# A change to a kernel

A Trainium2 kernel in raw Bass for eight cores. Each change is traced through the code before it is run; then its result is given, and at the end why.

## The inputs

The reference program's inputs, by name, type and shape, before any split over the cores:

~~~text
x: float32 [2, 2048, 512]
ctx_1024: float32 [2, 77, 512]
mask_BxS2_if1: int32 [2, 77]
L0_attn_W_q: float32 [512, 512]
L0_attn_W_k: float32 [512, 512]
L0_attn_W_v: float32 [512, 512]
L0_xattn_Wq: float32 [512, 512]
L0_xattn_Wk: float32 [512, 512]
L0_xattn_Wv: float32 [512, 512]
L0_xattn_Wo: float32 [512, 512]
L0_ffn_w1: float32 [2048, 512]
L0_ffn_b1: float32 [2048]
L0_ffn_w2: float32 [512, 2048]
L0_ffn_b2: float32 [512]
L1_attn_W_q: float32 [512, 512]
L1_attn_W_k: float32 [512, 512]
L1_attn_W_v: float32 [512, 512]
L1_attn_W_o: float32 [512, 512]
L1_attn_beta_param: float32 [16]
L1_xattn_w_sim: float32 [1536]
L1_xattn_b_sim: float32 [1]
L1_xattn_W_qv: float32 [2048, 512]
L1_xattn_b_qv: float32 [512]
L1_ffn_ln_scale: float32 [512]
L1_ffn_ln_bias: float32 [512]
L1_ffn_attn_w: float32 [512, 512]
L1_ffn_attn_b: float32 [512]
L1_ffn_gate_w: float32 [8, 512]
L1_ffn_w1: float32 [8, 512, 2048]
L1_ffn_b1: float32 [8, 2048]
L1_ffn_w2: float32 [8, 2048, 512]
L1_ffn_b2: float32 [8, 512]
L1_ffn_next_w: float32 [512, 512]
L1_ffn_next_b: float32 [512]
~~~

## The kernel

This version passes the check below. Parts that the changes do not touch are left out, as marked.

~~~python
from contextlib import ExitStack
import concourse.bass as bass
from concourse import mybir
F32 = mybir.dt.float32
BF16 = mybir.dt.bfloat16
I32 = mybir.dt.int32
ALU = mybir.AluOpType
ACT = mybir.ActivationFunctionType
AX_X = mybir.AxisListType.X
P = 128
B = 2
CORES = 8
PARTS = CORES // B
S = 2048
D = 512
DC = D // P
TB = S // P
OWN = TB // PARTS
LN_EPS = 1e-5
K = 77
H = 16
DK = D // H
HC = P // DK
# ... lines 24 to 30 left out
def run_stages(eng, stages, n=TB):
    for i in range(n + max(lag for lag, _ in stages)):
        for lag, stage in stages:
            if 0 <= i - lag < n:
                stage(i - lag, (i - lag) % 2)
# ... lines 36 to 63 left out
def l0_attention(nc, d, x, own, store, q_hat, gf, x0, ffn, ffn_raw, ffn_in, ident, ones, minus_half, consts):
    with ExitStack() as ctx:
# ... lines 66 to 92 left out
        ps = ph.banks()
        psT, psG = ps[:, 0], ps[:, 7]
# ... lines 95 to 141 left out
        def _(pool):
# ... lines 143 to 149 left out
            def layernorm_scale(t, p):
                reached(pool, mv_ready, t)
                freed(pool, rstd_ready, t)
                carry_wait(nc, pool, consts)
                nc.gpsimd.tensor_scalar(var_eps[:, p:p + 1], mv[:, p, 1:2], LN_EPS, None, ALU.add).then_inc(var_ready, 1)
                reached(pool, var_ready, t)
                nc.gpsimd.tensor_tensor(rstd[:, p:p + 1], var_eps[:, p:p + 1], minus_half[:, 0:1],
                                        ALU.pow).then_inc(rstd_ready, 1)
# ... lines 158 to 173 left out
        def _(dve):
            def normalise(t, p):
                dve.wait_ge(x_in[p], t // 2 * 16 + 16)
                nc.vector.bn_stats(stats[:, p, :], x[:, t]).then_inc(stats_done, 1)
                reached(dve, stats_done, t)
                carry_wait(nc, dve, consts)
                nc.vector.bn_aggr(mv[:, p, :], stats[:, p, :]).then_inc(mv_ready, 1)
                reached(dve, rstd_ready, t)
                freed(dve, xnT_psum, t)
                nc.vector.tensor_scalar(xn[:, p, :], x[:, t], mv[:, p, 0:1], rstd[:, p:p + 1],
                                        ALU.subtract, ALU.mult).then_inc(xn_ready, 1)
# ... lines 185 to 301 left out
        self.bias = ph.sb("bias", [P, 2, K], BF16)
# ... lines 303 to 313 left out
def l0_cross_attention(nc, d, x, q_hat, gf, x0, ffn, ident, identb, ones, minus_half, eps, consts):
    with ExitStack() as ctx:
# ... lines 316 to 327 left out
        ntop = ph.sb("ntop", [P, 2, H])
# ... lines 329 to 335 left out
        mean = ph.sb("mean", [P, 2])
# ... lines 337 to 342 left out
        ps = ph.banks()
        psT, psQ, psV, psY = ps[:, 0], ps[:, 1], ps[:, 6], ps[:, 7]
        psS = lambda j: ps[:, 2 + j % 2, 0:HC * K].rearrange("t (n k) -> t n k", n=HC)
        psW = psY[:, 0:2]
        psP = lambda g: ps[0:K, 4 + g % 2]
# ... lines 348 to 366 left out
        def _(pool):
# ... lines 368 to 370 left out
            def layernorm_scale(t, p):
                reached(pool, mv_ready, t)
                freed(pool, xn_ready, t)
                nc.gpsimd.tensor_tensor(var_eps[:, p:p + 1], mv[:, p, 1:2], eps[:], ALU.add).then_inc(var_ready, 1)
                reached(pool, var_ready, t)
                nc.gpsimd.tensor_tensor(rstd[:, p:p + 1], var_eps[:, p:p + 1], minus_half[:, 0:1],
                                        ALU.pow).then_inc(rstd_ready, 1)
# ... lines 378 to 388 left out
        def _(dve):
            def statistics(t, p):
                reached(dve, moved_ready, t)
                nc.vector.tensor_tensor(x[:, t], x[:, t], moved[:, p], ALU.add).then_inc(x_moved, 1)
                reached(dve, x_moved, t)
                carry_wait(nc, dve, consts)
                nc.vector.bn_stats(stats[:, p, :], x[:, t]).then_inc(stats_done, 1)
                reached(dve, stats_done, t)
                freed(dve, xn_ready, t)
                carry_wait(nc, dve, consts)
                nc.vector.bn_aggr(mv[:, p, :], stats[:, p, :]).then_inc(mv_ready, 1)
            def normalise(t, p):
                reached(dve, rstd_ready, t)
                freed(dve, xnT_psum, t)
                nc.vector.tensor_scalar(xn[:, p, :], x[:, t], mv[:, p, 0:1], rstd[:, p:p + 1],
                                        ALU.subtract, ALU.mult).then_inc(xn_ready, 1)
# ... lines 405 to 409 left out
            def tops(chunks):
                def stage(t, p):
                    for j in chunks:
                        reached(dve, scores, t, j + 1, DC)
                        freed(dve, exp_ready, t, j + 1, DC)
                        nc.vector.tensor_reduce(ntop[:, p, j * HC:(j + 1) * HC], psS(j), AX_X, ALU.max,
                                                negate=True).then_inc(top_ready, 1)
# ... lines 417 to 468 left out
            def peak(t, p):
                reached(dve, new_xn_ready, t)
                nc.vector.tensor_reduce(bound[:, p, 0:1], new_xn[:], AX_X, ALU.max,
                                        apply_absolute_value=True).then_inc(peak_ready, 1)
# ... lines 473 to 494 left out
        def _(act):
# ... lines 496 to 511 left out
            def high_xn(t, p):
                reached(act, xnT_psum, t)
                freed(act, qT_psum, t)
                nc.scalar.copy(xh[:, p].rearrange(flat), psT).then_inc(xh_ready, 1)
            def keep_pT(chunks):
                def stage(t, p):
                    for g in chunks:
# ... lines 519 to 523 left out
                        nc.scalar.copy(pT[:, g % 2].rearrange("k n t -> k (n t)"), psP(g)).then_inc(pT_ready, 1)
# ... lines 525 to 536 left out
            def integers(t, p):
                reached(act, rounded, t)
                nc.scalar.activation(ffn.early[:, t], new_xn[:], ACT.Copy, bias=-ROUND).then_inc(integers_ready, 1)
# ... lines 540 to 542 left out
        def _(pe):
# ... lines 544 to 558 left out
            def queries(t, p):
# ... lines 560 to 608 left out
            def weight_sum(t, p):
                if t == MEAN_AT:
                    pe.wait_ge(sum_ready, 1)
                    pe.wait_ge(x_added, MEAN_AT - 4)
                    nc.tensor.matmul(psW, ones[:], sum1[:], start=True, stop=True).then_inc(sum_psum, 1)
# ... lines 614 to 633 left out
def l0_ffn(nc, d, x, ffn, inf, attn_in, ident, identb, ones, minus_half, eps, consts):
    with ExitStack() as ctx:
# ... lines 636 to 639 left out
        ps = ph.banks()
# ... lines 641 to 656 left out
        psT = ps[:, 0, 0:D // 2].bitcast(BF16)
        psH = lambda n: ps[:, 1 + n]
# ... lines 659 to 733 left out
        def _(dve):
            def statistics(t, p):
                nc.vector.bn_stats(stats[:, p, :], x[:, t + EARLY]).then_inc(stats_done, 1)
# ... lines 737 to 741 left out
            def normalise(t, p):
                reached(dve, rs_own, t, 2, 6)
                freed(dve, qx_ready, t)
                nc.vector.tensor_scalar(xn[:, p, :], x[:, t + EARLY], mv[:, p, 0:1], rs[:, p, 1:2],
                                        ALU.subtract, ALU.mult).then_inc(xn_ready, 1)
            def top_x(t, p):
                reached(dve, xn_ready, t)
                freed(dve, ax_own, t, 1, 2)
                nc.vector.tensor_reduce(ax[:, p, 0:1], xn[:, p, :], AX_X, ALU.max,
                                        apply_absolute_value=True).then_inc(top_ready, 1)
# ... lines 752 to 757 left out
            def quantise(t, p):
                reached(dve, ax_own, t, 1, 2)
                nc.vector.reciprocal(ax[:, p, 2:3], ax[:, p, 1:2]).then_inc(ax_own, 1)
# ... lines 761 to 767 left out
            def bias(t, p):
# ... lines 769 to 787 left out
            def inverse_h(t, p):
                reached(dve, ah_own, t, 1, 2)
                nc.vector.reciprocal(ah[:, p, 2:3], ah[:, p, 1:2]).then_inc(ah_own, 1)
# ... lines 791 to 807 left out
        def _(act):
            def keep_qxT(t, p):
                reached(act, qxT_psum, t)
                freed(act, h_psum, t, 4, 4)
                nc.scalar.copy(qxT[:, p].rearrange("p c t -> p (c t)"), psT).then_inc(qxT_ready, 1)
# ... lines 813 to 820 left out
            def integers_of_x(t, p):
# ... lines 822 to 824 left out
                nc.scalar.activation(qx[:, p], xn[:, p], ACT.Copy, bias=-ROUND).then_inc(qx_ready, 1)
# ... lines 826 to 830 left out
            def scale_h(t, p):
                reached(act, kh_ready, t)
                nc.scalar.activation(hid[:, p], hid[:, p], ACT.Copy, scale=ah[:, p, 3:4], bias=ROUND).then_inc(h_rounded, 1)
# ... lines 834 to 893 left out
        self.norm = ph.sb("norm", [P, 2, DC])
        self.attn_bias = ph.sb("attn_bias", [P, DC])
# ... lines 896 to 899 left out
        self.ntop = ph.sb("ntop", [P, TB])
        self.parts = ph.sb("parts", [3 * 32, K], BF16)
        self.first_rows = ph.sb("first_rows", [3 * 32, P], BF16)
# ... lines 903 to 906 left out
        self.inner_bias = ph.sb("inner_bias", [P, DC])
        self.w2h, self.w2l = (ffn.first[:, n].rearrange("p (c n) -> p c n", c=DC) for n in range(2))
        self.raw_w, self.raw_inner = (inf.room(u).rearrange("p (c n) -> p c n", c=DC) for u in (6, 7))
# ... lines 910 to 915 left out
def l1_attention(nc, d, x, own, inf, late, ident, identb, ones, minus_half, eps, consts):
    with ExitStack() as ctx:
# ... lines 918 to 922 left out
        expo, relu = (inf.room(1)[:, n * 2 * D:(n + 1) * 2 * D].rearrange("p (w c s t) -> p w c s t", w=2, c=DC, s=2)
# ... lines 924 to 954 left out
        ps = ph.banks()
# ... lines 956 to 962 stand in the diff
        names = ("stats_done mv_ready rs_ready one_made mask_made xn_ready xnT_psum xh_ready xl_ready q_psum q_expo q_relu "
                 "q_read k_psum k_expo k_relu k_read v_psum v_ready sq_ready sk_ready skT_psum sk_kept readout "
                 "den_ready rden_ready beta_ready vprev_ready vd_ready fm_ready u_psum m_ready scores "
                 "top_ready shifted e_ready pair_ready inv_ready invr_ready pT_psum pT_ready pv mixed_ready "
                 "a_ready aT_psum ah_ready al_ready y_psum x_added beta_made picked_ready chosen").split()
        (stats_done, mv_ready, rs_ready, one_made, mask_made, xn_ready, xnT_psum, xh_ready, xl_ready, q_psum, q_expo, q_relu,
         q_read, k_psum, k_expo, k_relu, k_read, v_psum, v_ready, sq_ready, sk_ready, skT_psum, sk_kept, readout,
         den_ready, rden_ready, beta_ready, vprev_ready, vd_ready, fm_ready, u_psum, m_ready, scores,
         top_ready, shifted, e_ready, pair_ready, inv_ready, invr_ready, pT_psum, pT_ready, pv, mixed_ready,
# ... lines 972 to 985 left out
        def once(stage):
            return lambda t, p: stage() if t == 0 else None
        def finish(stage):
            return lambda t, p: stage() if t == TB - 1 else None
        def each(stage):
            return lambda t, p: stage(t) if t < DC else None
        @block.sync
        def _(sp):
# ... lines 994 to 996 left out
            sp.dma_start(late.norm[:], d["ln"]).then_inc(late.small_in, 16)
            sp.dma_start(late.attn_bias[:], d["b_f1a"]).then_inc(late.small_in, 16)
            sp.dma_start(late.raw_w, d["w_x1_2"]).then_inc(late.w2_in, 16)
            sp.dma_start(late.raw_inner, d["w_f1a"]).then_inc(late.inner_in, 16)
# ... lines 1001 to 1003 left out
        def _(pool):
# ... lines 1005 to 1011 left out
            def layernorm_scale(t, p):
                reached(pool, mv_ready, t)
                freed(pool, xn_ready, t)
                steps = [(rs[:, p, 0:1], mv[:, p, 1:2], eps[:], ALU.add),
                         (rs[:, p, 1:2], rs[:, p, 0:1], minus_half[:, 0:1], ALU.pow),
                         (rs[:, p, 2:3], mv[:, p, 0:1], rs[:, p, 1:2], ALU.mult),
                         (rs[:, p, 3:4], rs[:, p, 2:3], minus_one[:], ALU.mult)]
                for n, (to, a, b, op) in enumerate(steps):
                    if n:
                        reached(pool, rs_ready, t, n, 4)
                    nc.gpsimd.tensor_tensor(to, a, b, op).then_inc(rs_ready, 1)
# ... lines 1023 to 1053 left out
        def _(dve):
# ... lines 1055 to 1061 left out
            def common_row():
                crow, parts = late.crow, late.parts
                middle, last = slice(32, 64), slice(64, 96)
                nc.vector.memset(late.first_rows[:], 0.0).then_inc(late.rows_zero, 1)
                dve.wait_ge(late.rows_zero, 1)
                for n in range(3):
                    nc.vector.memset(late.first_rows[32 * n:32 * n + 1], 1.0).then_inc(late.rows_made, 1)
                dve.wait_ge(late.crow_psum, 1)
                nc.vector.tensor_scalar(crow[:], psRow, late.bsim[:], None, ALU.add).then_inc(late.crow_ready, 1)
                dve.wait_ge(late.crow_ready, 1)
                nc.vector.tensor_copy(parts[:], crow[0:96]).then_inc(late.crow_part, 1)
                dve.wait_ge(late.crow_part, 1)
                nc.vector.tensor_tensor(crow[middle], crow[middle], parts[middle], ALU.subtract).then_inc(late.crow_part, 1)
                nc.vector.tensor_tensor(crow[last], crow[last], parts[last], ALU.subtract).then_inc(late.crow_part, 1)
                dve.wait_ge(late.crow_part, 3)
                nc.vector.tensor_copy(parts[middle], crow[middle]).then_inc(late.crow_part, 1)
                nc.vector.tensor_copy(parts[last], crow[last]).then_inc(late.crow_part, 1)
                dve.wait_ge(late.crow_part, 5)
# ... lines 1080 to 1088 stand in the diff
                reached(dve, new_stats_done, t)
                freed(dve, new_rs_ready, t, 3, 4)
# ... lines 1091 to 1098 left out
            def sim_tops(t, p):
                reached(dve, sim_psum, t)
                nc.vector.tensor_reduce(late.ntop[:, t:t + 1], psSim, AX_X, ALU.max, negate=True).then_inc(sim_top, 1)
            def low_inner(c):
# ... lines 1103 to 1106 left out
            def statistics(t, p):
                nc.vector.bn_stats(stats[:, p, :], x[:, t]).then_inc(stats_done, 1)
                reached(dve, stats_done, t)
                freed(dve, rs_ready, t, 3, 4)
                carry_wait(nc, dve, consts)
                nc.vector.bn_aggr(mv[:, p, :], stats[:, p, :]).then_inc(mv_ready, 1)
# ... lines 1113 to 1135 left out
            def read_memory(s):
                def stage(t, p):
# ... lines 1138 to 1140 left out
                    nc.vector.tensor_scalar(flat_den, psM[:, :, :, DK], 1e-6, None, ALU.add).then_inc(den_ready, 1)
                    reached(dve, den_ready, t, s + 1, 2)
                    nc.vector.reciprocal(rden[:, s], den[:, s]).then_inc(rden_ready, 1)
# ... lines 1144 to 1158 left out
            def remember(s):
                def stage(t, p):
                    reached(dve, u_psum, t, s + 1, 2)
                    for g in range(HC):
                        r = slice(g * DK, (g + 1) * DK)
                        block = memory[r].rearrange("p c (g n) -> p c g n", g=HC)[:, :, g]
                        nc.vector.tensor_tensor(block, psM[r, :, g], block, ALU.add).then_inc(m_ready, 1)
                return stage
            def shift(t, p):
# ... lines 1168 to 1170 left out
                nc.vector.tensor_reduce(top[:, p], masked, AX_X, ALU.max).then_inc(top_ready, 1)
# ... lines 1172 to 1175 left out
            def combine(t, p):
                reached(dve, pv, t)
                nc.vector.reciprocal(inv[:, p].rearrange("p (r c n) -> p r c n", r=2, c=DC),
                                     psP[:, :, :, :, DK]).then_inc(inv_ready, 1)
# ... lines 1180 to 1189 left out
            def choose_last():
                k = OWN - 1
# ... lines 1192 to 1197 left out
                nc.vector.tensor_tensor(x[:, t], psB, x[:, t], ALU.add).then_inc(x_added, 1)
            run_stages(dve, [(4, shift), (3, read_memory(0)), (5, low_a), (6, finish(choose_last)), (6, new_statistics),
# ... lines 1200 to 1206 stand in the diff
            halves = "p (c s t) -> p c s t"
            def normalise(t, p):
                reached(act, rs_ready, t, 4, 4)
                freed(act, xnT_psum, t)
                nc.scalar.activation(xn[:, p, :], x[:, t], ACT.Identity, scale=rs[:, p, 1:2],
                                     bias=rs[:, p, 3:4]).then_inc(xn_ready, 1)
            def high_xn(t, p):
                reached(act, xnT_psum, t)
                freed(act, v_psum, t)
                nc.scalar.copy(xh[:, p].rearrange(flat), psT).then_inc(xh_ready, 1)
            def high_a(t, p):
                reached(act, aT_psum, t)
                freed(act, y_psum, t)
                nc.scalar.copy(ah[:, p].rearrange(flat), psT).then_inc(ah_ready, 1)
            def new_normalise(t, p):
                reached(act, new_rs_ready, t, 4, 4)
                reached(act, chosen, t)
                nc.scalar.activation(x[:, t], x[:, t], ACT.Identity, scale=new_rs[:, p, 1:2],
                                     bias=new_rs[:, p, 3:4]).then_inc(new_ready, 1)
# ... lines 1226 to 1229 left out
            def keep_sk(t, p):
                reached(act, skT_psum, t)
                freed(act, u_psum, t, 2, 2)
                nc.scalar.copy(sk[:, p], psT).then_inc(sk_kept, 1)
            def keep_pT(t, p):
                for g in range(2):
                    reached(act, pT_psum, t, g + 1, 2)
                    nc.scalar.copy(pT[:, g].rearrange(flat), psS[:, g * 512:(g + 1) * 512]).then_inc(pT_ready, 1)
            def keep_q(t, p):
# ... lines 1239 to 1241 left out
                nc.scalar.activation(expo[:, 0], view, ACT.Exp).then_inc(q_expo, 1)
# ... lines 1243 to 1245 left out
            def keep_k(t, p):
# ... lines 1247 to 1249 left out
                nc.scalar.activation(expo[:, 1], view, ACT.Exp).then_inc(k_expo, 1)
# ... lines 1251 to 1264 left out
            def exponentials(t, p):
                reached(act, shifted, t)
                nc.scalar.activation(score[:, p], score[:, p], ACT.Exp).then_inc(e_ready, 1)
# ... lines 1268 to 1270 left out
            def high_inner(c):
                act.wait_ge(late.inner_in, 16)
                nc.scalar.activation(late.inner_h[:, c], late.raw_inner[:, c], ACT.Copy,
                                     scale=late.norm[:, 0, c:c + 1]).then_inc(late.inner_high, 1)
# ... lines 1275 to 1280 left out
            nc.scalar.activation(rest[:].rearrange("p (r c n) -> p r c n", r=2, c=DC),
                                 beta[:].rearrange("p (c r n) -> p r c n", r=2, c=DC), ACT.Copy, scale=-1.0, bias=1.0).then_inc(beta_made, 1)
# ... lines 1283 to 1286 left out
        def _(pe):
            def turn_a(t, p):
# ... lines 1289 to 1294 left out
            def turn_xn(t, p):
                reached(pe, xn_ready, t)
                freed(pe, al_ready, t, back=4)
                freed(pe, sk_kept, t, back=2)
                freed(pe, xl_ready, t, back=1)
                for c in range(DC):
                    mm = nc.tensor.transpose(psT[:, c * P:(c + 1) * P], xn[:, p, c * P:(c + 1) * P], ident[:])
                mm.then_inc(xnT_psum, 1)
            def turn_sk(t, p):
                reached(pe, sk_ready, t)
                freed(pe, xl_ready, t, back=-1)
                freed(pe, al_ready, t, back=3)
                freed(pe, sk_kept, t, back=1)
                for c in range(DC):
                    mm = nc.tensor.transpose(psT[:, c * P:(c + 1) * P], skq[:, p, c, 1:3], ident[:])
                mm.then_inc(skT_psum, 1)
# ... lines 1311 to 1317 stand in the diff
                mm.then_inc(newT_psum, 1)
            def similarity(t, p):
# ... lines 1320 to 1324 left out
                nc.tensor.matmul(psSim, late.first_rows[:], late.parts[:], start=True, stop=False)
                for n, (s, w) in enumerate([(new_h, late.gh), (new_l, late.gh), (new_h, late.gl)]):
                    for c in range(DC):
                        mm = nc.tensor.matmul(psSim, s[:, p, c], w[:, c], start=False, stop=n == 2 and c == DC - 1)
                mm.then_inc(sim_psum, 1)
            def common_row():
                pe.wait_ge(late.wide_ready, DC)
# ... lines 1332 to 1345 stand in the diff
                    if s == 0:
                        freed(pe, m_ready, t, 2 * HC, 2 * HC, back=1)
                    else:
                        reached(pe, m_ready, t, HC, 2 * HC)
                    for c in range(DC):
                        mm = nc.tensor.matmul(psM[:, c].rearrange("p g n -> p (g n)"),
                                              skq[:, p, c, 2 * s:2 * s + 2], memory[:, c], start=True, stop=True)
                    mm.then_inc(readout, 1)
                return stage
            def sum_update(s):
                def stage(t, p):
                    r = rows[s]
                    reached(pe, sk_kept, t)
                    reached(pe, vd_ready, t, s + 1, 2)
                    reached(pe, fm_ready, t, s + 1, 2)
                    for h in range(H):
                        c, g = divmod(h, HC)
                        mm = nc.tensor.matmul(psM[g * DK:(g + 1) * DK, c, g], sk[r, p, h * DK:(h + 1) * DK],
                                              vd[r, p, h], start=True, stop=True)
                    mm.then_inc(u_psum, 1)
                return stage
# ... lines 1367 to 1382 left out
            def queries(t, p):
# ... lines 1384 to 1411 left out
            def turn_probs(t, p):
                reached(pe, e_ready, t)
                pairs = score[:, p].rearrange("t (j n) k -> t j (n k)", n=2)
                for g in range(2):
                    for n in range(4):
                        mm = nc.tensor.transpose(psS[:, (4 * g + n) * P:(4 * g + n + 1) * P], pairs[:, 4 * g + n], ident[:])
                    mm.then_inc(pT_psum, 1)
            def attend(t, p):
                reached(pe, pair_ready, t, 4, 4)
                for g in range(2):
                    reached(pe, pT_ready, t, g + 1, 2)
                    for c in range(DC):
                        j = 2 * c + g
                        for s in range(2):
# ... lines 1426 to 1433 stand in the diff
    if value > 0:
# ... lines 1435 to 1442 left out
def l1_context_and_ffn(nc, d, x, own, out, stored, inf, late, ident, ones, minus_half, eps, consts):
    flat = "p c t -> p (c t)"
    INNER_STEPS = 6
    with ExitStack() as ctx:
# ... lines 1447 to 1458 left out
        ntop = ph.sb("ntop", [P, OWN])
        minus_one = ph.sb("minus_one", [P, 1])
        one_made = ph.sem("one_made")
        col = ph.sb("col", [P, 8])
        weights = ph.sb("weights", [P, TB, DK])
        hc = ph.sb("hc", [P, DC])
        bias = ph.sb("bias", [P, D])
        ctx_rows = ph.sb("ctx_rows", [K, D])
        expo = ph.sb("expo", [P, OWN, K])
# ... lines 1468 to 1482 left out
        xL, xs, last = x[:, 0:OWN], x[:, OWN:2 * OWN], x[:, 14:16]
        xsh, xsl = (x[:, n].bitcast(BF16).rearrange("p (b c t) -> p b c t", b=2, c=DC) for n in (8, 9))
        hid = x[:, 10].rearrange("p (b t) -> p b t", b=2)
# ... lines 1486 to 1493 stand in the diff
        raw_in = [ph.sem(f"raw_in{r}") for r in range(RING)]
        (bias_in, rows_in, w03_in, next_in, v_in, next_high, next_low, stats_done, mv_ready, rs_ready, xn_ready,
# ... lines 1496 to 1504 stand in the diff
            "inv_ready probs_ready pT_psum pT_ready hq_psum xf_ready z_ready zh_ready zl_ready z_used b_added "
# ... lines 1506 to 1514 left out
        def own_freed(eng, sem, k, n=1, per=1, back=2):
            freed(eng, sem, k, n, per, back, OWN)
# ... lines 1517 to 1521 left out
        def _(sp):
            sp.dma_start(bias[:], d["b_x1"]).then_inc(bias_in, 16)
# ... lines 1524 to 1539 left out
            sp.wait_ge(stored, OWN * 16)
        @block.gpsimd
        def _(pool):
            tt = nc.gpsimd.tensor_tensor
            def layernorm_scale(t, p):
                reached(pool, mv_ready, t)
                own_freed(pool, xn_ready, t)
                steps = [(rs[:, p, 0:1], mv[:, p, 1:2], eps[:], ALU.add),
                         (rs[:, p, 1:2], rs[:, p, 0:1], minus_half[:, 0:1], ALU.pow),
                         (rs[:, p, 2:3], mv[:, p, 0:1], rs[:, p, 1:2], ALU.mult),
                         (rs[:, p, 3:4], rs[:, p, 2:3], minus_one[:], ALU.mult)]
                for n, (to, a, b, op) in enumerate(steps):
                    if n:
                        reached(pool, rs_ready, t, n, 4)
                    tt(to, a, b, op).then_inc(rs_ready, 1)
            def low_next(c):
                pool.wait_ge(next_high, c + 1)
                tt(next_l[:, c], next_raw[:, c], next_h[:, c], ALU.subtract).then_inc(next_low, 1)
            def low_first(g):
# ... lines 1559 to 1570 stand in the diff
                tt(xf[:, p], xh[:, k].rearrange(flat), xl[:, k].rearrange(flat), ALU.add).then_inc(xf_ready, 1)
            def add_bias(k, p):
# ... lines 1573 to 1575 left out
                tt(own[:, k], own[:, k], bias[:], ALU.add).then_inc(b_added, 1)
            def inner_roots(k, p):
# ... lines 1578 to 1580 left out
                own_freed(pool, xs_ready, k)
# ... lines 1582 to 1584 left out
                for n, (to, a, b, op) in enumerate(steps):
                    if n:
                        reached(pool, root_ready, k, n, INNER_STEPS)
# ... lines 1588 to 1599 stand in the diff
            run_stages(pool, [(1, inner_roots)], OWN)
            for c in range(DC):
                low_next(c)
            for t in range(OWN):
# ... lines 1604 to 1606 left out
        def _(dve):
            def statistics(t, p):
                nc.vector.bn_stats(stats[:, p, :], own[:, t]).then_inc(stats_done, 1)
            def aggregate(t, p):
                reached(dve, stats_done, t)
                own_freed(dve, rs_ready, t, 3, 4)
                carry_wait(nc, dve, consts)
                nc.vector.bn_aggr(mv[:, p, :], stats[:, p, :]).then_inc(mv_ready, 1)
            def low_xn(t, p):
                reached(dve, xh_ready, t)
                nc.vector.tensor_tensor(xl[:, t].rearrange(flat), psT(p), xh[:, t].rearrange(flat),
# ... lines 1618 to 1632 stand in the diff
            def scaled_weights(c):
                if c == 0:
                    dve.wait_ge(hc_ready, 1)
                    dve.wait_ge(w03_in, 32)
                if c >= 2:
                    dve.wait_ge(wcl_ready, c - 1)
                nc.vector.scalar_tensor_tensor(out=wc[:, c % 2], in0=w3[:, c], scalar=hc[:, c:c + 1], in1=w0[:, c],
                                               op0=ALU.mult, op1=ALU.add).then_inc(wc_ready, 1)
# ... lines 1641 to 1646 stand in the diff
                reached(dve, inv_ready, k)
                own_freed(dve, pT_psum, k)
                nc.vector.tensor_scalar(probs[:, p], expo[:, k], inv[:, k:k + 1], None, ALU.mult).then_inc(probs_ready, 1)
            def product(k, p):
                reached(dve, hq_psum, k)
                reached(dve, xf_ready, k)
                own_freed(dve, zl_ready, k)
                nc.vector.tensor_tensor(z[:, p], psH, xf[:, p], ALU.mult).then_inc(z_ready, 1)
            def low_z(k, p):
                reached(dve, zh_ready, k)
                own_freed(dve, z_used, k)
# ... lines 1658 to 1697 left out
            def last_bias_add(e, n):
                dve.wait_ge(n_psum, e * TE + n + 1)
                at_least(dve, x_added, e * TE + n - 1)
# ... lines 1701 to 1715 stand in the diff
            low_xn(2, 0)
            tops(1, 1)
# ... lines 1718 to 1742 stand in the diff
            dve.wait_ge(wl_ready, FIRST)
            for g in range(UNITS):
# ... lines 1745 to 1757 left out
        def _(act):
# ... lines 1759 to 1767 left out
            def normalise(t, p):
                reached(act, rs_ready, t, 4, 4)
                nc.scalar.activation(own_n[:, t], own[:, t], ACT.Identity, scale=rs[:, p, 1:2],
                                     bias=rs[:, p, 3:4]).then_inc(xn_ready, 1)
            def high_xn(t, p):
                reached(act, xnT_psum, t)
# ... lines 1774 to 1780 stand in the diff
                nc.scalar.activation(weights[:], late.ntop[:].unsqueeze(2).to_broadcast([P, TB, DK]), ACT.Exp,
                                     scale=-1.0, bias=col[:, 2:3], accum_out=col[:, 3:4]).then_inc(w_ready, 1)
# ... lines 1783 to 1785 left out
            def keep_sums():
                act.wait_ge(mean_psum, 1)
                nc.scalar.copy(sums, psM).then_inc(sums_ready, 1)
            def high_scaled_weights(c):
                act.wait_ge(wc_ready, c + 1)
                nc.scalar.copy(wch[:, c], wc[:, c % 2]).then_inc(wch_ready, 1)
            def keep_pT(k, p):
                reached(act, pT_psum, k)
                nc.scalar.copy(pT[:, k], psP).then_inc(pT_ready, 1)
# ... lines 1795 to 1798 left out
            def high_xs(k, p):
                reached(act, xsT_psum, k)
                own_freed(act, a_psum, k)
                nc.scalar.copy(xsh[:, p].rearrange(flat), psT(p)).then_inc(xsh_ready, 1)
            def high_a(k, p):
                reached(act, a_psum, k)
                for c in range(DC):
                    nc.scalar.activation(xah[:, c, k], psX(p)[:, c * P:(c + 1) * P], ACT.Identity,
                                         bias=late.inner_bias[:, c:c + 1]).then_inc(ah_ready, 1)
            def result(e):
                act.wait_ge(used, (e + 1) * FC)
                at_least(act, n_psum, e * TE)
                for j in range(DC):
                    nc.scalar.activation(eh[:, j], psE(j), ACT.Identity, bias=b2[:, e, j:j + 1]).then_inc(eh_ready, 1)
# ... lines 1813 to 1844 stand in the diff
            run_stages(act, [(2, high_xs), (3, high_a)], OWN)
            act.wait_ge(v_in, 48)
            for g in range(UNITS):
# ... lines 1848 to 1854 left out
                nc.scalar.activation(hid[:, g % 2], psU(g), ACT.Gelu, bias=b1[:, e, f:f + 1]).then_inc(gelu_done, 1)
# ... lines 1856 to 1866 left out
        def _(pe):
            def turn(bank, tile):
                for c in range(DC):
                    mm = nc.tensor.transpose(bank[:, c * P:(c + 1) * P], tile[:, c * P:(c + 1) * P], ident[:])
                return mm
            def turn_xn(t, p):
                reached(pe, xn_ready, t)
                own_freed(pe, xl_ready, t)
# ... lines 1875 to 1886 stand in the diff
                    pe.wait_ge(late.w1_in, 16)
# ... lines 1888 to 1895 stand in the diff
                                          stop=t >= TB - HC)
                mm.then_inc(mean_psum, 1)
            def mean():
                pe.wait_ge(sums_ready, 1)
                pe.wait_ge(rsum_ready, 1)
                for c in range(DC):
                    mm = nc.tensor.matmul(psC[:, c:c + 1], sums[:, c * P:(c + 1) * P], col[:, 5:6], start=True, stop=True)
                mm.then_inc(hc_psum, 1)
            def turn_probs(k, p):
                reached(pe, probs_ready, k)
                own_freed(pe, pT_ready, k, back=1)
                nc.tensor.transpose(psP, probs[:, p], ident[:]).then_inc(pT_psum, 1)
# ... lines 1908 to 1914 stand in the diff
                    mm = nc.tensor.matmul(psH[:, c * P:(c + 1) * P], ctx_rows[:, c * P:(c + 1) * P], pT[:, k],
                                          start=True, stop=True)
                mm.then_inc(hq_psum, 1)
# ... lines 1918 to 1923 stand in the diff
                reached(pe, zl_ready, k)
                for s, w in [(zh, late.w2h), (zl, late.w2h), (zh, late.w2l)]:
                    for c in range(DC):
                        mm = nc.tensor.matmul(psY(k), s[:, p, c], w[:, c], start=False, stop=False)
                mm.then_inc(z_used, 1)
# ... lines 1929 to 1934 left out
            def turn_xs(k, p):
                reached(pe, xs_ready, k)
                own_freed(pe, xsl_ready, k)
                turn(psT(p), xs[:, k]).then_inc(xsT_psum, 1)
            def inner(k, p):
                reached(pe, xsl_ready, k)
                if k == 0:
                    pe.wait_ge(top_ready, OWN)
                    pe.wait_ge(exp_ready, OWN)
                    pe.wait_ge(z_ready, OWN)
# ... lines 1945 to 1973 left out
            def last_projection(e, n):
                at_least(pe, biased, e * TE + n - 1)
                pe.wait_ge(next_low, DC)
                for c in range(DC):
                    pe.wait_ge(el_ready, e * DC + c + 1)
                    for m, (s, w) in enumerate([(eh, next_h), (el, next_h), (eh, next_l)]):
# ... lines 1980 to 1986 stand in the diff
            weighted_sums()
            similarity(0, 0)
# ... lines 1989 to 2008 stand in the diff
            for g in range(UNITS):
                up(g)
# ... lines 2011 to 2017 left out
def build(nc, d, out):
    with ExitStack() as ctx:
# ... lines 2020 to 2022 left out
        ident = ph.sb("ident", [P, P])
        ones = ph.sb("ones", [P, P])
# ... lines 2025 to 2031 left out
        with nc.Block() as block:
            @block.gpsimd
            def _(pool):
                nc.gpsimd.memset(ident[:], 0.0).then_inc(made, 1)
                nc.gpsimd.memset(ones[:], 1.0).then_inc(made, 1)
# ... lines 2037 to 2114 left out
~~~

## The check

Each version is built for the chip and then run in the instruction-level simulator with its race detector on. The run must end, and the outputs must be finite and agree with the reference within bounds. A version can fail by a data race, a semaphore race, a deadlock, NaN or inf, wrong values, a read of memory that it has not written, or a refusal by the build. The simulator fills memory that was never written with NaN and refuses most reads of bytes that still belong to an earlier tile.

## Change 1, to the kernel above

~~~diff
--- before.py
+++ after.py
@@ -956,7 +956,7 @@
         psT, psA, psB = ps[:, 0], ps[:, 1], ps[:, 2]
         psS = ps[:, 3:5].rearrange("p b n -> p (b n)")
         psNew = ps[:, 5]
-        psSim, psRow, psBias = ps[:, 5, 0:K], ps[:, 5, P:P + K], ps[:, 5, 2 * P:2 * P + DC]
+        psSim, psRow = ps[:, 5, 0:K], ps[:, 5, P:P + K]
         psP = ps[:, 3:5, 0:H * (DK + 1) // 2].rearrange("p r (c n k) -> p r c n k", c=DC, n=2)
         psM = (ps[:, 6:8].rearrange("p b (c n) -> p (b c) n", c=2)[:, :, 0:HC * (DK + 1)]
                .rearrange("p c (g n) -> p c g n", g=HC))
@@ -1080,9 +1080,6 @@
                 nc.vector.tensor_tensor(crow[last], crow[last], parts[last], ALU.subtract).then_inc(late.crow_part, 1)
                 dve.wait_ge(late.crow_part, 6)
                 nc.vector.tensor_copy(parts[last], crow[last]).then_inc(late.crow_part, 1)
-            def inner_bias():
-                dve.wait_ge(late.bias_psum, DC)
-                nc.vector.tensor_tensor(late.inner_bias[:], psBias, late.attn_bias[:], ALU.add).then_inc(late.bias_ready, 1)
             def new_statistics(t, p):
                 reached(dve, x_added, t)
                 nc.vector.bn_stats(new_stats[:, p, :], x[:, t]).then_inc(new_stats_done, 1)
@@ -1200,7 +1197,7 @@
                              (3, remember(0)), (7, sim_tops), (2, sigma_q),
                              (1, low_xn), (0, statistics), (4, combine), (3, read_memory(1)), (2, sigma_k),
                              (6, low_new), (5, residual), (3, remember(1)), (1, once(context_weights)),
-                             (3, once(common_row)), (5, once(inner_bias)), (10, each(low_inner))])
+                             (5, once(common_row)), (10, each(low_inner))])
         @block.scalar
         def _(act):
             flat = "p c t -> p (c t)"
@@ -1311,7 +1308,7 @@
             def turn_new(t, p):
                 reached(pe, new_ready, t)
                 if t == 0:
-                    pe.wait_ge(late.bias_ready, 1)
+                    pe.wait_ge(late.crow_ready, 1)
                 freed(pe, sim_top, t, back=1)
                 for c in range(DC):
                     mm = nc.tensor.transpose(psNew[:, c * P:(c + 1) * P], x[:, t, c * P:(c + 1) * P], ident[:])
@@ -1332,14 +1329,6 @@
                 for c in range(DC):
                     mm = nc.tensor.matmul(psRow, late.wide[:, c], late.ctxT[:, c], start=c == 0, stop=c == DC - 1)
                 mm.then_inc(late.crow_psum, 1)
-            def inner_bias():
-                pe.wait_ge(late.crow_ready, 1)
-                pe.wait_ge(late.inner_in, 16)
-                for j in range(DC):
-                    for c in range(DC):
-                        mm = nc.tensor.matmul(psBias[:, j:j + 1], late.raw_inner[:, c, j * P:(j + 1) * P],
-                                              late.norm[:, 1, c:c + 1], start=c == 0, stop=c == DC - 1)
-                    mm.then_inc(late.bias_psum, 1)
             def read_memory(s):
                 def stage(t, p):
                     reached(pe, sq_ready, t, 2, 2)
@@ -1426,8 +1415,7 @@
                             mm = nc.tensor.matmul(psP[rows[s], g, c].rearrange("t n k -> t (n k)"), pT[:, g, c, rows[s]],
                                                   vpair[:, p, s, j].rearrange("t n k -> t (n k)"), start=True, stop=True)
                 mm.then_inc(pv, 1)
-            run_stages(pe, [(2, once(common_row)), (4, once(inner_bias)),
-                            (3, turn_sk), (3, read_memory(0)), (5, turn_a), (2, queries), (4, turn_probs), (3, sum_update(0)),
+            run_stages(pe, [(5, once(common_row)), (3, turn_sk), (3, read_memory(0)), (5, turn_a), (2, queries), (4, turn_probs), (3, sum_update(0)),
                             (1, turn_xn), (2, keys), (7, similarity), (4, attend), (3, read_memory(1)), (2, values),
                             (6, turn_new), (5, out_projection), (3, sum_update(1)), (3, local_scores)])
 def at_least(eng, sem, value):
@@ -1486,8 +1474,9 @@
         hh, hl = (x[:, 11].bitcast(BF16)[:, n * 2 * TN:(n + 1) * 2 * TN].rearrange("p (b t) -> p b t", b=2) for n in range(2))
         eh, el = (x[:, n].bitcast(BF16).rearrange("p (c t) -> p c t", c=DC) for n in (12, 13))
         ps = ph.banks()
-        psT, psS, psH, psP, psM = (lambda p: ps[:, p]), ps[:, 2, 0:K], ps[:, 3], ps[0:K, 7, 0:P], ps[:, 3]
-        psC = ps[:, 3, 0:DC]
+        psT, psS, psH, psP, psM = (lambda p: ps[:, p]), (lambda p: ps[:, 2, p * P:p * P + K]), ps[:, 3], ps[0:K, 7, 0:P], ps[:, 6]
+        psTops, psPeak, psSum = ps[0:1, 2, 2 * P:3 * P], ps[:, 2, 3 * P:3 * P + 1], ps[:, 2, 3 * P + 1:3 * P + 2]
+        psC, psBias = ps[:, 2, 3 * P + 2:3 * P + 2 + DC], ps[:, 2, 3 * P + 8:3 * P + 8 + DC]
         psW = ps[0:K, 4]
         psY, psX = (lambda k: ps[:, 4 + k]), (lambda p: ps[:, 2 + p])
         psU, psE, psN = (lambda u: ps[:, u % 2, 0:TN]), (lambda j: ps[:, 4 + j, 0:TN]), (lambda n: ps[:, 2 + n % 2])
@@ -1496,9 +1485,9 @@
          xnT_psum, xh_ready, xl_ready, sim_psum, top_ready, exp_ready) = (ph.sem(n) for n in (
             "bias_in rows_in w03_in next_in v_in next_high next_low stats_done mv_ready rs_ready xn_ready "
             "xnT_psum xh_ready xl_ready sim_psum top_ready exp_ready").split())
-        (peak_ready, peak_known, npeak_ready, w_ready, sum_known, rsum_ready, mean_psum, sums_ready, hc_psum, hc_ready,
+        (peak_ready, tops_turned, top_known, peak_spread, npeak_ready, w_ready, sum_known, rsum_ready, mean_psum, sums_ready, hc_psum, hc_ready,
          wc_ready, wch_ready, wcl_ready) = (ph.sem(n) for n in (
-            "peak_ready peak_known npeak_ready w_ready sum_known rsum_ready mean_psum sums_ready hc_psum hc_ready "
+            "peak_ready tops_turned top_known peak_spread npeak_ready w_ready sum_known rsum_ready mean_psum sums_ready hc_psum hc_ready "
             "wc_ready wch_ready wcl_ready").split())
         (inv_ready, probs_ready, pT_psum, pT_ready, hq_psum, xf_ready, z_ready, zh_ready, zl_ready, z_used, b_added,
          y_psum, x_ready) = (ph.sem(n) for n in (
@@ -1559,12 +1548,6 @@
                 pool.wait_ge(wh_ready, g + 1)
                 tt(wl[:, g].rearrange("p w c t -> p (w c t)"), raw[:, g], wh[:, g].rearrange("p w c t -> p (w c t)"),
                    ALU.subtract).then_inc(wl_ready, 1)
-            def peak():
-                pool.wait_ge(peak_ready, 1)
-                nc.gpsimd.partition_all_reduce(col[:, 1:2], col[:, 0:1], P, bass.bass_isa.ReduceOp.max).then_inc(peak_known, 1)
-            def sum_weights():
-                pool.wait_ge(w_ready, 1)
-                nc.gpsimd.partition_all_reduce(col[:, 4:5], col[:, 3:4], P, bass.bass_isa.ReduceOp.add).then_inc(sum_known, 1)
             def whole_xn(k, p):
                 reached(pool, xl_ready, k)
                 own_freed(pool, z_ready, k)
@@ -1588,12 +1571,7 @@
                     tt(to, a, b, op).then_inc(root_ready, 1)
             nc.gpsimd.memset(minus_one[:], -1.0).then_inc(one_made, 1)
             pool.wait_ge(one_made, 1)
-            peak()
-            layernorm_scale(0, 0)
-            layernorm_scale(1, 1)
-            sum_weights()
-            layernorm_scale(2, 0)
-            layernorm_scale(3, 1)
+            run_stages(pool, [(0, layernorm_scale)], OWN)
             run_stages(pool, [(0, whole_xn), (0, add_bias)], OWN)
             for g in range(FIRST):
                 low_first(g)
@@ -1618,15 +1596,18 @@
                                         ALU.subtract).then_inc(xl_ready, 1)
             def tops(t, p):
                 reached(dve, sim_psum, t)
-                nc.vector.tensor_reduce(ntop[:, t:t + 1], psS, AX_X, ALU.max, negate=True).then_inc(top_ready, 1)
+                nc.vector.tensor_reduce(ntop[:, t:t + 1], psS(p), AX_X, ALU.max, negate=True).then_inc(top_ready, 1)
             def peak():
                 nc.vector.tensor_reduce(col[:, 0:1], late.ntop[:], AX_X, ALU.min, negate=True).then_inc(peak_ready, 1)
+            def top_of_all():
+                dve.wait_ge(tops_turned, 1)
+                nc.vector.tensor_reduce(col[0:1, 1:2], psTops, AX_X, ALU.max, negate=True).then_inc(top_known, 1)
             def minus_peak():
-                dve.wait_ge(peak_known, 1)
-                nc.vector.tensor_scalar(col[:, 2:3], col[:, 1:2], -1.0, None, ALU.mult).then_inc(npeak_ready, 1)
+                dve.wait_ge(peak_spread, 1)
+                nc.vector.tensor_copy(col[:, 2:3], psPeak).then_inc(npeak_ready, 1)
             def inverse_sum():
                 dve.wait_ge(sum_known, 1)
-                nc.vector.reciprocal(col[:, 5:6], col[:, 4:5]).then_inc(rsum_ready, 1)
+                nc.vector.reciprocal(col[:, 5:6], psSum).then_inc(rsum_ready, 1)
             def keep_means():
                 dve.wait_ge(hc_psum, 1)
                 nc.vector.tensor_copy(hc[:], psC).then_inc(hc_ready, 1)
@@ -1641,6 +1622,9 @@
             def low_scaled_weights(c):
                 dve.wait_ge(wch_ready, c + 1)
                 nc.vector.tensor_tensor(wcl[:, c], wc[:, c % 2], wch[:, c], ALU.subtract).then_inc(wcl_ready, 1)
+            def inner_bias():
+                dve.wait_ge(late.bias_psum, DC)
+                nc.vector.tensor_tensor(late.inner_bias[:], psBias, late.attn_bias[:], ALU.add).then_inc(late.bias_ready, 1)
             def divide(k, p):
                 reached(dve, exp_ready, k)
                 nc.vector.reciprocal(inv[:, k:k + 1], total[:, k:k + 1]).then_inc(inv_ready, 1)
@@ -1701,15 +1685,14 @@
                 nc.vector.tensor_tensor(last[:, n % 2], psN(n), last_bias[:], ALU.add).then_inc(biased, 1)
             peak()
             statistics(0, 0)
+            top_of_all()
             aggregate(0, 0)
             minus_peak()
-            statistics(1, 1)
-            aggregate(1, 1)
-            inverse_sum()
-            for k in (2, 3):
+            for k in range(1, OWN):
                 statistics(k, k % 2)
                 aggregate(k, k % 2)
             low_xn(0, 0)
+            inverse_sum()
             low_xn(1, 1)
             tops(0, 0)
             divide(0, 0)
@@ -1718,25 +1701,26 @@
             divide(1, 1)
             keep_means()
             low_xn(3, 1)
+            scaled_weights(0)
+            product(0, 0)
             tops(2, 0)
             divide(2, 0)
-            product(0, 0)
             low_z(0, 0)
+            scaled_weights(1)
+            product(1, 1)
             tops(3, 1)
             divide(3, 1)
-            product(1, 1)
             low_z(1, 1)
-            scaled_weights(0)
-            scaled_weights(1)
+            low_scaled_weights(0)
             product(2, 0)
-            low_scaled_weights(0)
+            low_scaled_weights(1)
             low_z(2, 0)
+            scaled_weights(2)
             product(3, 1)
-            low_scaled_weights(1)
             low_z(3, 1)
-            scaled_weights(2)
+            low_scaled_weights(2)
             scaled_weights(3)
-            low_scaled_weights(2)
+            inner_bias()
             low_scaled_weights(3)
             run_stages(dve, [(0, residual), (1, inner_normalise), (2, low_xs), (3, low_a)], OWN)
             dve.wait_ge(v_in, 48)
@@ -1774,7 +1758,7 @@
                 nc.scalar.copy(xh[:, t].rearrange(flat), psT(p)).then_inc(xh_ready, 1)
             def exponentials(k, p):
                 reached(act, top_ready, k)
-                nc.scalar.activation(expo[:, k], psS, ACT.Exp, bias=ntop[:, k:k + 1],
+                nc.scalar.activation(expo[:, k], psS(p), ACT.Exp, bias=ntop[:, k:k + 1],
                                      accum_out=total[:, k:k + 1]).then_inc(exp_ready, 1)
             def mean_exponentials():
                 act.wait_ge(npeak_ready, 1)
@@ -1813,32 +1797,32 @@
             def last_gelu(e, n):
                 act.wait_ge(biased, e * TE + n + 1)
                 nc.scalar.activation(last[:, n % 2], last[:, n % 2], ACT.Gelu).then_inc(last_ready, 1)
+            mean_exponentials()
             normalise(0, 0)
-            mean_exponentials()
             normalise(1, 1)
             high_xn(0, 0)
             normalise(2, 0)
             high_xn(1, 1)
+            normalise(3, 1)
             keep_context()
-            normalise(3, 1)
-            keep_sums()
             exponentials(0, 0)
             high_xn(2, 0)
+            keep_sums()
             exponentials(1, 1)
             high_xn(3, 1)
             keep_pT(0, 0)
             exponentials(2, 0)
+            high_scaled_weights(0)
             keep_pT(1, 1)
             high_z(0, 0)
             exponentials(3, 1)
             keep_pT(2, 0)
+            high_scaled_weights(1)
             high_z(1, 1)
             keep_pT(3, 1)
-            high_scaled_weights(0)
-            high_scaled_weights(1)
             high_z(2, 0)
+            high_scaled_weights(2)
             high_z(3, 1)
-            high_scaled_weights(2)
             high_scaled_weights(3)
             for g in range(FIRST):
                 high_weights(g)
@@ -1875,12 +1859,12 @@
                 turn(psT(p), own_n[:, t]).then_inc(xnT_psum, 1)
             def similarity(t, p):
                 reached(pe, xl_ready, t)
-                own_freed(pe, top_ready, t, back=1)
-                own_freed(pe, exp_ready, t, back=1)
-                nc.tensor.matmul(psS, late.first_rows[:], late.parts[:], start=True, stop=False)
+                own_freed(pe, top_ready, t)
+                own_freed(pe, exp_ready, t)
+                nc.tensor.matmul(psS(p), late.first_rows[:], late.parts[:], start=True, stop=False)
                 for n, (s, w) in enumerate([(xh[:, t], late.gh), (xl[:, t], late.gh), (xh[:, t], late.gl)]):
                     for c in range(DC):
-                        mm = nc.tensor.matmul(psS, s[:, c], w[:, c], start=False, stop=n == 2 and c == DC - 1)
+                        mm = nc.tensor.matmul(psS(p), s[:, c], w[:, c], start=False, stop=n == 2 and c == DC - 1)
                 mm.then_inc(sim_psum, 1)
             def context_w1(c):
                 if c == 0:
@@ -1888,8 +1872,22 @@
                 mm = nc.tensor.matmul(psW, late.ctxT[:, c], late.raw_w[:, c], start=c == 0, stop=c == DC - 1)
                 if c == DC - 1:
                     mm.then_inc(late.cw_psum, 1)
+            def turn_tops():
+                pe.wait_ge(peak_ready, 1)
+                nc.tensor.transpose(psTops, col[:, 0:1], ident[:]).then_inc(tops_turned, 1)
+            def spread_peak():
+                pe.wait_ge(top_known, 1)
+                nc.tensor.matmul(psPeak, ones[0:1], col[0:1, 1:2], start=True, stop=True).then_inc(peak_spread, 1)
+            def inner_bias():
+                pe.wait_ge(late.inner_in, 16)
+                for j in range(DC):
+                    for c in range(DC):
+                        mm = nc.tensor.matmul(psBias[:, j:j + 1], late.raw_inner[:, c, j * P:(j + 1) * P],
+                                              late.norm[:, 1, c:c + 1], start=c == 0, stop=c == DC - 1)
+                    mm.then_inc(late.bias_psum, 1)
             def weighted_sums():
                 pe.wait_ge(w_ready, 1)
+                nc.tensor.matmul(psSum, ones[:], col[:, 3:4], start=True, stop=True).then_inc(sum_known, 1)
                 for t in range(TB):
                     g = t % HC
                     mm = nc.tensor.matmul(psM[g * DK:(g + 1) * DK], weights[:, t], x[:, t], start=t < HC,
@@ -1908,7 +1906,6 @@
             def context_means(k, p):
                 if k == 0:
                     pe.wait_ge(rows_in, 16)
-                    pe.wait_ge(hc_ready, 1)
                 reached(pe, pT_ready, k)
                 own_freed(pe, z_ready, k, back=1)
                 for c in range(DC):
@@ -1918,6 +1915,8 @@
             def project_context(k, p):
                 if k == 0:
                     pe.wait_ge(late.cw_kept, 1)
+                if k == 2:
+                    pe.wait_ge(sums_ready, 1)
                 if k == OWN - 1:
                     pe.wait_ge(pT_ready, OWN)
                 nc.tensor.matmul(psY(k), pT[:, k], late.cw1, start=True, stop=False)
@@ -1980,7 +1979,10 @@
                         mm = nc.tensor.matmul(psN(n), s[:, c, n * P:(n + 1) * P], w[:, c], start=m + c == 0,
                                               stop=m == 2 and c == DC - 1)
                 mm.then_inc(n_psum, 1)
-            for c in range(DC):
+            turn_tops()
+            context_w1(0)
+            spread_peak()
+            for c in range(1, DC):
                 context_w1(c)
             turn_xn(0, 0)
             turn_xn(1, 1)
@@ -1989,20 +1991,21 @@
             turn_xn(2, 0)
             similarity(1, 1)
             turn_xn(3, 1)
+            mean()
             turn_probs(0, 0)
-            mean()
             similarity(2, 0)
+            context_means(0, 0)
             turn_probs(1, 1)
-            context_means(0, 0)
             similarity(3, 1)
+            context_means(1, 1)
+            inner_bias()
             turn_probs(2, 0)
             project_context(0, 0)
-            context_means(1, 1)
+            context_means(2, 0)
+            project_context(1, 1)
             turn_probs(3, 1)
-            project_context(1, 1)
-            context_means(2, 0)
+            context_means(3, 1)
             project_context(2, 0)
-            context_means(3, 1)
             project_context(3, 1)
             run_stages(pe, [(0, project), (2, turn_xs), (3, inner)], OWN)
             pe.wait_ge(x_ready, OWN)
~~~

### Trace

1. Inventory.
- l1_attention: `psBias` leaves bank 5. Both `inner_bias` functions leave. `common_row` moves to lag 5 on DVE and PE. `turn_new` waits on `late.crow_ready` instead of `late.bias_ready`.
- Second phase, PSUM: `psS(p)` becomes two column ranges of bank 2. `psTops`, `psPeak`, `psSum`, `psC` and `psBias` also enter bank 2. `psM` moves from bank 3 to bank 6.
- Semaphores: `tops_turned`, `top_known` and `peak_spread` are new, and `peak_known` goes.
- Pool: both all-reduces go.
- DVE: new `top_of_all` and `inner_bias`, with `minus_peak` and `inverse_sum` now reading PSUM, and a new order.
- ACT: new order, and `exponentials` reads `psS(p)`.
- PE: new `turn_tops`, `spread_peak`, `inner_bias` and sum matmul. `similarity` uses the default back=2. The `hc_ready` wait leaves `context_means`. `project_context(2)` waits on `sums_ready`. The order is new.

2. Do the columns of bank 2 overlap? `psS(0)` holds 0..76 and `psS(1)` 128..204. `psTops` holds 256..383, `psPeak` 384, `psSum` 385, `psC` 386..389 and `psBias` 392..395. All are disjoint and below 512, so no bytes collide among them.

3. Are the new operands legal? `turn_tops` turns `col[:, 0:1]` [128,1] into [1,128]. `spread_peak` contracts over one partition: `ones[0:1]` [1,128] against `col[0:1, 1:2]` [1,1] gives [128,1]. `psSum` is ones against `col[:, 3:4]`, [128,1]. All outputs are fp32 in PSUM, read by DVE with one PSUM input each. The sign also holds: `col[:, 0:1]` is each row's peak, `negate=True` gives minus the global peak, and the copy to `col[:, 2:3]` keeps it as the bias that `mean_exponentials` needs. Values are right.

4. Accumulation flags in bank 2. A start flag clears the bits of the whole bank in the written quadrants, not the data. PE runs matmuls in program order, and each `similarity` group, each column group of `inner_bias`, and each single matmul finishes before the next group. No open group in bank 2 is cut.

5. l1_attention, bank 5. PE `common_row` at i=5 writes `psRow`. DVE reads it and increments `crow_ready`. `turn_new(0)` at i=6 waits `crow_ready` 1 before rewriting the same columns. `similarity(0)` at i=7 needs the parts, and its left-out lines 1320-1324 hold any wait on them. DVE reaches `common_row` in its own i=5 pass, before its i=6 work. The removed `bias_ready` wait had protected a block that is gone from here.

6. Can the opening deadlock? DVE `peak` leads to PE `turn_tops`, DVE `top_of_all`, PE `spread_peak` after `context_w1(0)`, DVE `minus_peak`, and ACT `mean_exponentials`. PE then passes `w_ready`. `mean()` wants `sums_ready`. ACT reaches `keep_sums` after `exponentials(0)` and `high_xn(2)`, which need `tops(0)` and `turn_xn(2)`, both earlier than `mean()`. The chain moves.

7. Middle and end. `context_means(1)` wants `pT_ready` 2 and `z_ready` 1. ACT `keep_pT(1)` follows `exponentials(2)`, which needs DVE `tops(2)` after `product(0)`, whose `hq_psum` 1 is already issued. `low_z(2)` wants `z_used` 1 from `project_context(0)`. PE issues that before `context_means(3)` (needs `z_ready` 3, given by `product(2)`) and `project_context(3)` (needs `pT_ready` 4, reached through `divide(3)`). `scaled_weights(2)` has `wcl_ready` 1, and `scaled_weights(3)` has 2. No cycle appears in the printed lines.

8. Bank 6: `psM` is written by `weighted_sums`, read by ACT `keep_sums`, then `psY(2)` takes the bank. `if k == 2: pe.wait_ge(sums_ready, 1)` orders that. `psH` no longer shares bank 3 with `psC`, so dropping the `hc_ready` wait loses no byte ordering.

9. Is bank 2 ever used by two engines at once? Before, `back=1` on `top_ready` and `exp_ready` made `similarity(1)` wait for both readers of `similarity(0)`. Now `own_freed(pe, top_ready, t)` and `own_freed(pe, exp_ready, t)` use back=2, so at t=1 they demand nothing. `similarity(1)` waits only `xl_ready` 2. DVE issues `low_xn(1, 1)`, which raises `xl_ready` to 2, and then `tops(0, 0)`, which reads `psS(0)` in bank 2. PE writes `psS(1)` in the same bank over the same 128 partitions. Neither waits for the other. By the Trainium skill's PSUM page, two engines in one bank and quadrant collide even on disjoint columns, so the disjointness of step 2 is no defence.

10. Other pairs of the same kind. ACT `exponentials(0)` reads bank 2 after `top_ready` 1, while `similarity(1)` may write it. DVE `inverse_sum` reads `psSum` right after `low_xn(0, 0)`, whose `xl_ready` 1 releases `similarity(0)`. PE `inner_bias` waits only `late.inner_in`, and just before it `similarity(3)` required only `top_ready` 2 and `exp_ready` 2, so `tops(3)` can read bank 2 during it. The removed attention version had `pe.wait_ge(late.crow_ready, 1)` before writing `psBias`, although those columns were disjoint from `psRow` and it read nothing of crow. That wait kept the bank to one engine; its moved copy has no equivalent.

11. Moved reads. `late.raw_inner` is `inf.room(7)`, now read by PE in the second phase. Whether a second-phase load reuses room 7 stands in left-out lines, so it remains open. `high_a` on ACT reads `late.inner_bias` with no direct wait on `bias_ready`. `a_psum` comes after `xsl_ready`, which DVE's `low_xs` raises after `inner_bias` in its FIFO queue. The same chain puts PE `inner(0)`, which rewrites bank 2, after the read of `psBias`. These close by queue order.

12. Weighing. Values, flags and wait counts hold in the printed code. What stands is unordered PE writes against DVE and ACT reads in bank 2, met first around `psSum` and `similarity(0)` or at `similarity(1)` against `tops(0)`. Room 7 is a second, unproved risk of the same class. A detector that compares bytes alone would let bank 2 through. One that follows banks would stop there. The forecast is a PSUM bank conflict reported as a race.

Verdict before the run: it fails with a data race (chance of passing: 39 in 100).

### Result

The version failed with a data race.

~~~text
PsumBankConflict: PSUM bank conflict (core 0): PE WRITE(l1_banks) and the earlier DVE READ(l1_banks) both use PSUM bank 2, partitions 0-31, and nothing orders them: the earlier instruction is DVE instruction #1414 and engine PE is only synchronized with DVE instructions through #1413.
Prior Instruction I-14915 : DVE Reciprocal wait:S[l1_sum_known]>=1 out=[dt.float32@l1_col_set+5:[[8, 128], [1, 1]]] in=[dt.float32@l1_banks_set+1409:[[4096, 128], [1, 1]]]  update:S[l1_rsum_ready]++1
Current Instruction I-15661 :  PE Matmult wait:S[l1_xl_ready]>=1 out=[dt.float32@l1_banks_set+1024:[[4096, 128], [1, 77]]] in=[dt.bfloat16@store_parts_set:[[77, 96], [1, 77]], dt.bfloat16@store_first_rows_set:[[128, 96], [1, 128]]] start_tensor_calc=True stop_tensor_calc=False tile_size=(128, 128) tile_position=(0, 0) 
~~~

## Trying a fix

Step 10 named this pair: DVE #1414, `inverse_sum`, reads `psSum` (offset 1409, bank 2); I-15661, `similarity(0)`, waits only `xl_ready` 1, covering DVE through #1413. It needs `rsum_ready`. Likewise `keep_means` against `similarity(2)` needs `hc_ready`; step 9's pair needs separate banks, preserving back=2.

~~~diff
--- before.py
+++ after.py
@@ -1475,5 +1475,5 @@
         eh, el = (x[:, n].bitcast(BF16).rearrange("p (c t) -> p c t", c=DC) for n in (12, 13))
         ps = ph.banks()
-        psT, psS, psH, psP, psM = (lambda p: ps[:, p]), (lambda p: ps[:, 2, p * P:p * P + K]), ps[:, 3], ps[0:K, 7, 0:P], ps[:, 6]
+        psT, psS, psH, psP, psM = (lambda p: ps[:, p]), (lambda p: ps[:, 2 + 3 * p, 0:K]), ps[:, 3], ps[0:K, 7, 0:P], ps[:, 6]
         psTops, psPeak, psSum = ps[0:1, 2, 2 * P:3 * P], ps[:, 2, 3 * P:3 * P + 1], ps[:, 2, 3 * P + 1:3 * P + 2]
         psC, psBias = ps[:, 2, 3 * P + 2:3 * P + 2 + DC], ps[:, 2, 3 * P + 8:3 * P + 8 + DC]
@@ -1862,4 +1862,8 @@
                 own_freed(pe, top_ready, t)
                 own_freed(pe, exp_ready, t)
+                if t == 0:
+                    pe.wait_ge(rsum_ready, 1)
+                if t == 2:
+                    pe.wait_ge(hc_ready, 1)
                 nc.tensor.matmul(psS(p), late.first_rows[:], late.parts[:], start=True, stop=False)
                 for n, (s, w) in enumerate([(xh[:, t], late.gh), (xl[:, t], late.gh), (xh[:, t], late.gl)]):
~~~

The waits put both DVE reads before the PE writes. Odd scores use bank 5; `context_means(2)` waits `pT_ready` 3, after `exponentials(3)`, before `project_context(1)` takes it. `context_means(1)` waits `pT_ready` 2, after `exponentials(2)`, before `inner_bias`. Both producers precede the new waits, so no cycle appears. The main risk is hidden: `late.raw_inner` or the earlier scaled weights may meet a reuse in left-out lines. Passing is more likely than not. Chance of passing: 70 in 100.

The patched version passed the check.

The pass confirms that the two waits and the odd scores' move to bank 5 clear the conflicts without closing a cycle; the patched version was not run on a chip. The patch cures the fault. It keeps the change's double buffer and gives up `similarity(0)` running beside `inverse_sum`, and `similarity(2)` beside `keep_means`. No run tested the `hc_ready` wait or the bank move alone. The forecast's risk in left-out lines did not show.

## Why change 1 failed

The rule that decides the case is the one on the PSUM page of the Trainium skill: two engines in one bank and quadrant collide whatever the columns, so a release that covers only an earlier instruction of the reader's queue is not enough.

In the passing kernel the sum went through a Pool all-reduce in `col`, outside PSUM. `psS` alone had bank 2 in this stretch, guarded by `back=1`, while `psC` lay in bank 3 and `context_means(0)` waited for `hc_ready` before writing that bank.

On a chip an overlap in time raises `PSUM_COLLISION` and can corrupt the read; whether these two would overlap is not run.

The trace in hindsight. The forecast was right. Step 10 names the reported pair exactly, and step 9 supplies the bank rule and a second real pair. In the patched version that pair no longer shares a bank, since `similarity(1)` writes bank 5 while `tops(0)` and `exponentials(0)` read bank 2. The `psBias` pair of step 10 is gone too: `tops(3)` reads bank 5, and `context_means(1)` puts the last even readers before `inner_bias`. `keep_means` against `similarity(2)` is a further pair, which step 10 does not list.

Steps 5 and 11 left points to unprinted lines: the wait on the parts, and reuse of `inf.room(7)`. The patched version keeps both and passes, so the simulator finds no fault there. Step 12 left open whether the detector follows banks; the message shows that it does.

To carry over. When small PSUM results are packed into spare columns of a bank in use, or a bank's `back=1` guard is loosened, list every engine's access to that bank and require an order, by a wait or a chain of waits, between any two accesses by different engines that share a 32-partition quadrant of it, even for disjoint columns.
